# A change to a kernel

A Trainium2 kernel in raw Bass. Each change is traced through the code before it is run; then its result is given, and at the end why.

## The inputs

The reference program's inputs, by name, type and shape:

~~~text
L0_attn_hidden_states: float32 [4, 1024, 128]
L0_attn_w_q: float32 [1024, 128]
L0_attn_w_k: float32 [256, 128]
L0_attn_w_v: float32 [256, 128]
L0_attn_w_o: float32 [128, 1024]
L0_attn_w_kgen: float32 [3, 128]
L0_attn_b_kgen: float32 [3]
L0_attn_w_conv: float32 [128, 1, 3]
L0_attn_b_conv: float32 [128]
L0_ffn_Wr: float32 [128, 8]
L0_ffn_br: float32 [8]
L0_ffn_W1: float32 [8, 128, 512]
L0_ffn_b1: float32 [8, 512]
L0_ffn_W2: float32 [8, 512, 128]
L0_ffn_b2: float32 [8, 128]
L1_attn_Wqkv: float32 [1536, 128]
L1_attn_Wo: float32 [128, 512]
L1_ffn_router_w: float32 [128, 16]
L1_ffn_router_b: float32 [16]
L1_ffn_w1: float32 [16, 128, 256]
L1_ffn_b1: float32 [16, 256]
L1_ffn_w2: float32 [16, 256, 128]
L1_ffn_b2: float32 [16, 128]
~~~

## The kernel

This version passes the check below. Parts that the changes do not touch are left out, as marked.

~~~python
from contextlib import ExitStack
import numpy as np
import concourse.bass as bass
from concourse import mybir
F32, BF16, F16, U32 = (mybir.dt.float32, mybir.dt.bfloat16, mybir.dt.float16, mybir.dt.uint32)
ALU = mybir.AluOpType
ACT = mybir.ActivationFunctionType
AX = mybir.AxisListType.X
P = 128
BANK = 512
START = 1
PLACES = 2
EPS = 1e-5
def gated_layers(nc, x_in, w_q, w_k, w_v, w_o, w_kgen, b_kgen, w_conv, b_conv,
                 wr0, br0, w1_0, b1_0, w2_0, b2_0, w_qkv, w_o1, wr1, br1, w1_1, b1_1, w2_1, b2_1,
                 pos_t, out):
    B, S, C = x_in.shape
    D = 64
    NH = w_q.shape[0] // D
    NKV = w_k.shape[0] // D
    REP = NH // NKV
    T = S // P
    NT = B * T
    HALF = T // 2
    NCH = S // D
# ... lines 26 to 30 left out
    SCALE = float(D) ** -0.5
    MASKED = -1e30
    F16_MAX = 65504.0
    names = [("q", w_q), ("k", w_k), ("v", w_v), ("o", w_o), ("qkv", w_qkv), ("o1", w_o1)]
    col, n = {}, 0
    for name, w in names:
        col[name] = n
        n += w.shape[0] * w.shape[1] // C
    WCOLS = n
    ctx = ExitStack()
    with ctx:
        def sb(name, shape, dt=F32):
            return ctx.enter_context(nc.sbuf_tensor(name, shape, dt))
        def sem(name):
            return ctx.enter_context(nc.semaphore(name))
        ps = ctx.enter_context(nc.psum_tensor("ps", [P, 8, BANK], F32))
        x_sb = sb("x_sb", [P, NT, C])
        xnt = sb("xnt", [P, B, S + 2])
        big1 = sb("big1", [P, 2, 8, BANK])
        big2 = sb("big2", [P, T, NH * D])
        wt = sb("wt", [P, WCOLS])
        hcur = sb("hcur", [P, S])
        hcur_odd = sb("hcur_odd", [P, S])
        big3 = sb("big3", [P, 8, BANK])
        kst = sb("kst", [P, NKV, S], F16)
        kst2 = sb("kst2", [P, NKV, S], F16)
        vbd = sb("vbd", [P, NKV, T, OC])
        qhi = [sb(f"qhi{i}", [P, S], F16) for i in range(2)]
        q2 = [sb(f"q2{i}", [P, S], F16) for i in range(2)]
        wq_dup = [sb(f"wq_dup{i}", [P, P]) for i in range(2)]
        wk_dup = sb("wk_dup", [P, NKV, P])
        spare = big3[:].rearrange("p a b -> p (a b)")
        weighted_sb = [spare[:, i * S:(i + 1) * S].rearrange("p (a b) -> p a b", b=D) for i in range(2)]
        ident = sb("ident", [P, P])
# ... lines 65 to 73 stand in the diff
        att_t = [sb(f"att_t{i}", [P, 8, P]) for i in range(2)]
        prod = [sb(f"prod{i}", [P, C]) for i in range(2)]
        stat = sb("stat", [P, 4, NT])
# ... lines 77 to 106 left out
        def named(*names):
            return [sem(name) for name in names]
# ... lines 109 to 114 left out
        dve_step, centered, squared, var_ready, std_ready, normed, xt_psum, xt_copied = named(
            "dve_step", "centered", "squared", "var_ready", "std_ready", "normed", "xt_psum", "xt_copied")
        ctx_ready, dyn_psum, sig_ready, gate_psum, route_psum, route_ready = named(
# ... lines 118 to 127 stand in the diff
            "pv_psum", "o_ready", "y_psum", "prod_ready", "x_ready")
        logits_psum, shifted, r_exp, share_ready, st_psum1, e_ready1 = named(
# ... lines 130 to 145 left out
        flat2 = big2[:].rearrange("p a b -> p (a b)")
# ... lines 147 to 176 left out
        PART_TILES = (0, 1, 2, HALF)
        UNITS = [[(0, blk) for blk in range(HALF)], [(1, blk) for blk in range(T)]]
# ... lines 179 to 185 stand in the diff
        w2e = experts[:, 1].rearrange("p b (n c) -> p b n c", c=C)
        b2e = att_t[0][0:1, 0:B, :]
# ... lines 188 to 221 stand in the diff
            eng.wait_ge(signal, tally[0])
        def each_head1(eng, b, do):
            with eng.Fori(0, NH1 // 2 - 1) as g:
                for p in range(2):
                    do(b * NH1 + g * 2 + p, g * 2 + p, p, 3)
            for p in range(2):
                do(b * NH1 + NH1 - 2 + p, NH1 - 2 + p, p, 1 - p)
# ... lines 229 to 236 left out
        def _(sp):
# ... lines 238 to 240 left out
            for name, w in names:
                dst = wraw[:, col[name]:col[name] + w.shape[0] * w.shape[1] // C]
# ... lines 243 to 253 left out
            sp.dma_start(br0_sb[:], br0.rearrange("(a e) -> a e", a=1)).then_inc(small_loaded, 16)
            sp.dma_start(wr1_sb[:], wr1).then_inc(pos_loaded, 16)
            sp.dma_start(br1_sb[:], br1.rearrange("(a e) -> a e", a=1).to_broadcast([P, E1])).then_inc(pos_loaded, 16)
            sp.dma_start(b2_sb[:], b2_1).then_inc(pos_loaded, 16)
            for f in range(F1 // P):
                sp.dma_start(b1_sb[:, f, :], b1_1[:, f * P:(f + 1) * P].rearrange("e p -> p e"),
                             allow_slow_non_contiguous=True).then_inc(pos_loaded, 16)
            sp.wait_ge(var_ready, B)
            sp.wait_ge(route_ready, 1)
            for b in range(B):
                e = sp.value_load(route_idx[0:1, b, 0:1], min_val=0, max_val=E0 - 1)
                sp.dma_start(w1e[:, b, :], w1_0[e]).then_inc(expert_loaded[b], 16)
                sp.dma_start(w2e[:, b], w2_0[e].rearrange("(n p) c -> p n c", p=P)).then_inc(expert_loaded[b], 16)
# ... lines 267 to 273 stand in the diff
            sp.dma_start(up_w, w1_1.rearrange("e c f -> c e f")).then_inc(experts_loaded, 16)
            for f in range(F1 // P):
                sp.dma_start(down_w[:, :, f, :], w2_1[:, f * P:(f + 1) * P, :].rearrange("e p c -> p e c")).then_inc(experts_loaded, 16)
            for b in range(B):
                sp.wait_ge(x1_ready, (b + 1) * T)
                sp.dma_start(out[b].rearrange("(t p) c -> p t c", p=P),
                             x_sb[:, b * T:(b + 1) * T, :]).then_inc(stored, 16)
            sp.wait_ge(stored, 16 * B)
        @block.gpsimd
        def _(pool):
# ... lines 284 to 305 left out
            last.then_inc(wk_ready, 1)
            def permute(b):
                pool.wait_ge(conv_ready, b + 1)
                if b:
                    pool.wait_ge(v_psum, b * NKV)
                nc.gpsimd.tensor_copy(hperm.rearrange("p (u c r) -> p c u r", u=U, c=NCH),
                                      hcurs[b % 2][:].rearrange("p (c u r) -> p c u r", u=U, c=NCH)).then_inc(perm_ready, 1)
# ... lines 313 to 344 stand in the diff
            nc.gpsimd.memset(carry[:, :, 0:1], 0.0).then_inc(masks_ready, 1)
            pool.wait_ge(acc_ready, PLACES * 4 + NT // 4 * E1 * 4)
            chain(pool_step, nc.gpsimd.memset(kst2[D:P, 0:2, :], 0.0), pool, step)
            chain(pool_step, nc.gpsimd.memset(kst2[MROWS, 0:2, :], 1.0), pool, step)
# ... lines 349 to 366 left out
        def _(act):
# ... lines 368 to 389 left out
            def gated(b):
                def hidden(u):
# ... lines 392 to 396 left out
                    act.wait_ge(f1_psum, b * U + u + 1)
                    nc.scalar.activation(hmids[b % 2][:, f, half * BANK:(half + 1) * BANK], ps[:, 4 + u % 2, :], ACT.Relu,
                                         bias=b1e[:, b, f:f + 1]).then_inc(f1_ready, 1)
                def gate_tile(t):
                    act.wait_ge(f2_psum, (b - 1) * T + t + 1)
                    nc.scalar.activation(g_all[:, (b - 1) * T + t, :], ps[:, 2 + t % 2, 0:C], ACT.Silu).then_inc(g_ready, 1)
                for i in range(U):
                    if b < B:
                        hidden(i)
                    if b > 0:
# ... lines 407 to 481 stand in the diff
                act.wait_ge(xt_copied, B * W1B + (b + 1) * W1B)
                nc.scalar.copy(x_hi[:, b * S:(b + 1) * S], xnt[:, b, 1:S + 1]).then_inc(x_hi_ready, 1)
# ... lines 484 to 486 left out
            nc.scalar.copy(up_hi, up_w).then_inc(w_hi_ready, 1)
            nc.scalar.copy(down_hi, down_w).then_inc(w_hi_ready, 1)
            for u in range(NT // 4):
# ... lines 490 to 492 left out
                nc.scalar.copy(att_t[u % 2][0:E1, 0:4, :].rearrange("p a b -> p (a b)"), ps[0:E1, u % 2, :]).then_inc(ct_ready, 1)
# ... lines 494 to 509 left out
            with act.Fori(0, B) as b:
# ... lines 511 to 513 left out
                def leading(H, p, i):
                    which, half = PARTS[i]
                    cols = slice(half * BANK, (half + 1) * BANK)
# ... lines 517 to 522 left out
                def max_rows1(H, p, half):
                    act.wait_ge(mt1_psum, START + H * 2 + half + 1)
                    for t in range(HALF):
                        c0 = half * BANK + t * P
                        last = nc.scalar.copy(q2[p][MROWS, c0:c0 + P], mt_ps[32 * t:32 * t + 32, :])
                    last.then_inc(mt1_ready, 1)
                def exps1(H, units, tiles_done=None):
                    for half, blk in units:
# ... lines 531 to 534 left out
                        c0 = unit_cols(half, blk)
# ... lines 536 to 560 left out
        def _(dve):
# ... lines 562 to 568 left out
            def do(ins):
                chain(dve_step, ins, dve, step)
            dve.wait_ge(ident_ready, 1)
            do(nc.vector.tensor_copy(ident_h[:], ident[:]))
            do(nc.vector.tensor_reduce(row_chunk[:], ident[:].rearrange("p (s c) -> p c s", c=16), AX, ALU.add))
            nc.vector.tensor_copy(ident_f16[:], ident[:])
            for i in range(2):
                nc.vector.tensor_reduce(chunk_rows[:, i * 16:(i + 1) * 16], ident[:].rearrange("p (c r) -> p c r", c=16), AX,
                                        ALU.add)
# ... lines 578 to 586 stand in the diff
            def norm_dve(L):
                bs = lambda b: slice(b * T, (b + 1) * T)
                for b in range(B):
                    if L == 0:
                        dve.wait_ge(x_loaded[b], 16)
                    do(nc.vector.tensor_reduce(stat[:, 0, bs(b)], x_sb[:, bs(b), :], AX, ALU.add))
                    do(nc.vector.tensor_scalar(stat[:, 1, bs(b)], stat[:, 0, bs(b)], 1.0 / C, None, ALU.mult))
                    nc.vector.tensor_tensor(xn[:, bs(b), :], x_sb[:, bs(b), :], wide(stat[:, 1, bs(b)], C),
                                            ALU.subtract).then_inc(centered, 1)
# ... lines 596 to 624 left out
            def convolve(b, k):
                wg, hc = lambda k: conv_wg[:, b, k:k + 1], hcurs[b % 2]
                if k == 0:
                    if b >= 2:
                        dve.wait_ge(perm_ready, b - 1)
                        dve.wait_ge(q_psum, (b - 1) * NH)
                    nc.vector.tensor_scalar(hc[:], xnt[:, b, 1:S + 1], wg(1), wg(3), ALU.mult,
                                            ALU.add).then_inc(conv_step, 1)
                else:
                    dve.wait_ge(conv_step, b * 2 + k)
                    first = 0 if k == 1 else 2
                    nc.vector.scalar_tensor_tensor(out=hc[:], in0=xnt[:, b, first:first + S], scalar=wg(first),
# ... lines 637 to 713 stand in the diff
                dve.wait_ge(x_hi_ready, b + 1)
                nc.vector.tensor_tensor(x_lo[:, b * S:(b + 1) * S], xnt[:, b, 1:S + 1], x_hi[:, b * S:(b + 1) * S],
                                        ALU.subtract).then_inc(x_lo_ready, 1)
# ... lines 717 to 723 left out
            nc.vector.tensor_tensor(rt[0], rt[0], wide(row, E1), ALU.subtract).then_inc(shifted, 1)
# ... lines 725 to 758 left out
            def chunk(k, more):
                for e in range(E1):
# ... lines 761 to 763 left out
                    for t in range(4):
# ... lines 765 to 767 left out
                        dst = whole if e == E1 - 1 else acc[:, t, :]
# ... lines 769 to 778 left out
            with dve.Fori(0, B) as b:
                nc.vector.tensor_copy(hcur[:], xnt[:, b, 1:S + 1]).then_inc(h1_ready, 1)
                def add_positions(H, i):
                    which, half = PARTS[i]
                    cols = slice(half * BANK, (half + 1) * BANK)
# ... lines 784 to 787 left out
                def rest(H, p, i):
                    which, half = PARTS[i]
                    cols = slice(half * BANK, (half + 1) * BANK)
# ... lines 791 to 849 left out
        def _(pe):
# ... lines 851 to 884 left out
            def gated(b):
# ... lines 886 to 894 left out
                def gate_tile(t):
                    n, hm = (b - 1) * T + t, hmids[(b - 1) % 2]
                    if t == 0:
                        pe.wait_ge(f1_ready, b * U)
# ... lines 899 to 903 left out
                    nc.tensor.matmul(ps[:, 2 + t % 2, 0:C], ones_row[:], b2e[:, b - 1, :], start=False,
                                     stop=True).then_inc(f2_psum, 1)
                for i in range(U):
                    if b < B:
                        hidden(i)
                    if b > 0:
# ... lines 910 to 965 stand in the diff
                    pe.wait_ge(q_ready, h + 1)
# ... lines 967 to 1066 stand in the diff
            tile = lambda n: xnt[:, n // T, 1 + n % T * P:1 + (n % T + 1) * P]
            for n in range(NT):
                last = nc.tensor.matmul(ps[:, 6, n * E1:(n + 1) * E1], tile(n), wr1_sb[:], start=True, stop=True)
# ... lines 1070 to 1091 left out
            def up(k, e, wait=True):
                for f in range(F1 // P):
                    if wait:
                        pe.wait_ge(up_ready, (k * E1 + e) * 2 + f - 3)
                    dst = ps[:, 2 * (e % 2) + f, :]
# ... lines 1097 to 1101 left out
            def down(k, e):
# ... lines 1103 to 1105 left out
                for t in range(4):
                    dst = ps[:, 4 + e % 2, t * C:(t + 1) * C]
# ... lines 1108 to 1128 left out
            with pe.Fori(0, B) as b:
                pe.wait_ge(h1_ready, b + 1)
                for t in range(T):
                    if t >= 2:
                        pe.wait_ge(v1_ready, b * T + t - 1)
                    wv = wt[:, col["qkv"]:col["qkv"] + NH1 * 3 * D].rearrange("p (h d) -> p h d", h=NH1)
# ... lines 1135 to 1159 left out
                def turned_scores1(H, p, units, first=False):
                    for half, blk in units:
                        u = H * NU + unit_index(half, blk)
                        c0 = unit_cols(half, blk)
# ... lines 1164 to 1167 left out
                        dst = ps[:, unit_bank1(half, blk), c0:BANK]
# ... lines 1169 to 1266 left out
~~~

## The check

Each version is built for the chip and then run in the instruction-level simulator with its race detector on. The run must end, and the outputs must be finite and agree with the reference within bounds. A version can fail by a data race, a semaphore race, a deadlock, NaN or inf, wrong values, a read of memory that it has not written, or a refusal by the build. The simulator fills memory that was never written with NaN and refuses most reads of bytes that still belong to an earlier tile.

## Change 1, to the kernel above

~~~diff
--- before.py
+++ after.py
@@ -65,9 +65,8 @@
         ident_h = sb("ident_h", [P, P], BF16)
         row_chunk = sb("row_chunk", [P, 16])
         ident_f16 = sb("ident_f16", [P, P], F16)
-        negm = [sb(f"negm_{i}", [P, HALF, 16]) for i in range(2)]
-        mhls = [sb(f"mhl{i}", [P, HALF, 32], F16) for i in range(2)]
-        mhl = mhls[0]
+        negm = [sb(f"negm_{i}", [P, HALF, 32]) for i in range(2)]
+        mhl = sb("mhl", [P, HALF, 32], F16)
         chunk_rows = sb("chunk_rows", [P, 32])
         row_chunks = sb("row_chunks", [P, 4, P])
         zinv = sb("zinv", [P, P])
@@ -118,10 +117,10 @@
             "ctx_ready", "dyn_psum", "sig_ready", "gate_psum", "route_psum", "route_ready")
         conv_ready, conv_step = named("conv_ready", "conv_step")
         f1_psum, f1_ready, f2_psum, g_ready = named("f1_psum", "f1_ready", "f2_psum", "g_ready")
-        wk_ready, perm_ready, k_psum, k_hi, k_ready, v_psum, v_ready, q_psum, q_hi, q_ready = named(
-            "wk_ready", "perm_ready", "k_psum", "k_hi", "k_ready", "v_psum", "v_ready", "q_psum", "q_hi", "q_ready")
-        s_psum, s_max, mhi_ready, m_ready, mt_psum, mt_ready = named(
-            "s_psum", "s_max", "mhi_ready", "m_ready", "mt_psum", "mt_ready")
+        wk_ready, perm_ready, k_psum, k_hi, k_ready, v_psum, v_ready, q_psum, q_copied, q_hi, q_ready = named(
+            "wk_ready", "perm_ready", "k_psum", "k_hi", "k_ready", "v_psum", "v_ready", "q_psum", "q_copied", "q_hi",
+            "q_ready")
+        s_psum, s_max, mt_psum, mt_ready = named("s_psum", "s_max", "mt_psum", "mt_ready")
         st_psum, e_ready, sum_step, sum_ready, z_psum, zinv_ready, zb_psum, p_ready = named(
             "st_psum", "e_ready", "sum_step", "sum_ready", "z_psum", "zinv_ready", "zb_psum", "p_ready")
         pv_psum, o_ready, y_psum, prod_ready, x_ready = named(
@@ -179,7 +178,10 @@
         xn = big1[:].rearrange("p a b c -> p (a b c)")[:, 0:NT * C].rearrange("p (t c) -> p t c", c=C)
         sq = big1[:].rearrange("p a b c -> p (a b c)")[:, NT * C:2 * NT * C].rearrange("p (t c) -> p t c", c=C)
         wraw = big2[:].rearrange("p a b -> p (a b)")[:, 0:WCOLS]
-        outs = flat2.rearrange("p (f q) -> p f q", f=NH // 2)
+        fourth_region = flat2[:, 0:T * BANK].rearrange("p (u q) -> p u q", q=BANK)
+        V = flat2[:, T * BANK:T * BANK + NKV * T * D].rearrange("p (g u d) -> p g u d", g=NKV, d=D)
+        outs = flat2[:, 12 * BANK:14 * BANK].rearrange("p (a q) -> p a q", a=2)
+        q_whole = flat2[:, 14 * BANK:16 * BANK].rearrange("p (a q) -> p a q", a=2)
         hmids = [w.rearrange("p (f t) -> p f t", f=F0 // P) for w in (spare, flat2[:, 0:F0 // P * S])]
         experts = flat1[:, NT * C:NT * C + 2 * B * F0].rearrange("p (w b f) -> p w b f", w=2, b=B)
         w1e = experts[:, 0]
@@ -188,34 +190,38 @@
         g_all = vbd[:].rearrange("p k t c -> p (k t c)")[:, 0:NT * C].rearrange("p (t c) -> p t c", c=C)
         hcurs = [hcur, hcur_odd]
         hperm = pos2
-        V = kst[:, 2:4, :].rearrange("p a b -> p (a b)").bitcast(F32).rearrange("p (a u d) -> p a u d", a=2, d=D)
-        q_whole = kst2[:, 2:4, :].rearrange("p a b -> p (a b)").bitcast(F32).rearrange("p (a q) -> p a q", a=2)
-        sums = [w[:].rearrange("p (a f) c -> p a (f c)", a=2) for w in att_t]
+        sums = [w[:].rearrange("p f c -> p (f c)")[:, 0:BANK] for w in att_t]
         SLOTS = B * NH * 2
         U = S // P
         MROWS = slice(D, D + 32)
         mt_ps = ps[:, 7, :].bitcast(F16)[:, 0:P]
+        turned = ps[:, 7, 0:P]
+        z_ps = ps[:, 7, P:2 * P]
         s_ps = ps[:, 0:2, :].rearrange("p a b -> p (a b)")
         W1B = S // BANK
         def wide(ap, n):
             shape = list(ap.shape) + [n]
             return ap.unsqueeze(len(ap.shape)).to_broadcast(shape)
         def head_of(h):
-            pair = h // 4 % (NH // 2)
-            return h // (2 * NH), 2 * pair + h % 2, pair // (REP // 2), h // 2 % 2
-        def group_of(h):
-            return h // (4 * REP // 2)
+            pair = h // 2 % (NH // 2)
+            return h // (4 * NH // 2), 2 * pair + h % 2, pair // (REP // 2), h // NH % 2
         def weights_of(h):
-            return big1[:, 1] if h % 2 else (big1[:, 0], big3[:])[h // 2 % 2]
+            return (big1[:, 0], big1[:, 1], big3[:], fourth_region)[h % 4]
         def q_place(h):
             return h % 4 // 2, slice(h % 2 * BANK, (h % 2 + 1) * BANK)
-        def key_part(h):
-            return h % 8 - 4 if h % 8 in (4, 5) and 0 <= h // 8 + 1 < B * NKV else None
-        def takes_values(h):
-            return h % 8 == 6 and 0 <= h // 8 + 1 < B * NKV
-        def output_tiles(h):
-            b, o = h // (2 * NH) - 1, h % (2 * NH)
-            return (b, 2 * o) if o < HALF and 0 <= b < B else None
+        SHARED = {1: ("key", 2, 1), 3: ("value", 1, 0), 5: ("key", 3, 0), 7: ("key", 3, 1), 9: ("value", 2, 0),
+                  11: ("value", 3, 0), 21: ("key", 0, 0), 23: ("key", 0, 1), 25: ("key", 1, 0), 27: ("key", 1, 1),
+                  29: ("value", 0, 0), 31: ("key", 2, 0)}
+        def shared_of(h):
+            if h % (2 * NH) not in SHARED:
+                return None
+            what, g, i = SHARED[h % (2 * NH)]
+            b = h // (2 * NH) + (1 if h % (2 * NH) > NH else 0)
+            return (what, b, g, i) if 0 <= b < B else None
+        def pair_asked(h):
+            return h // 2 + 2 if h % 2 == 0 and 0 <= h // 2 + 2 < SLOTS // 2 else None
+        def pair_left(h):
+            return h // 2 - 2 if 0 <= h // 2 - 2 < SLOTS // 2 else None
         def chain(signal, ins, eng, tally):
             tally[0] += 1
             ins.then_inc(signal, 1)
@@ -267,7 +273,7 @@
                 sp.dma_start(b1e[:, b, :], b1_0[e].rearrange("(n p) -> p n", p=P),
                              allow_slow_non_contiguous=True).then_inc(expert_loaded[b], 16)
                 sp.dma_start(b2e[:, b, :], b2_0[e].rearrange("(a c) -> a c", a=1)).then_inc(expert_loaded[b], 16)
-            sp.wait_ge(x_ready, B * T)
+            sp.wait_ge(x_ready, B * 2)
             sp.dma_start(pos2[0:D, :], pos_t).then_inc(pos_loaded, 16)
             sp.dma_start(pos2[D:P, :], pos_t).then_inc(pos_loaded, 16)
             sp.wait_ge(xt_psum, 2 * B * W1B)
@@ -313,32 +319,29 @@
             def q_rest(h):
                 i, cols = q_place(h)
                 pool.wait_ge(q_hi, h + 1)
+                if h >= 4:
+                    pool.wait_ge(st_psum, (h - 3) * U)
                 nc.gpsimd.tensor_tensor(q2[i][0:D, cols], q_whole[0:D, h % 2], qhi[i][0:D, cols],
                                         ALU.subtract).then_inc(q_ready, 1)
-            def sum_units(h):
+            def sum_units(h, units):
                 e, w = weights_of(h), sums[h % 2]
-                if h >= 2:
-                    pool.wait_ge(z_psum, h - 1)
-                pool.wait_ge(e_ready, h * U + 4)
-                nc.gpsimd.tensor_tensor(w, e[:, 0:2], e[:, 2:4], ALU.add).then_inc(sum_step, 1)
-                pool.wait_ge(e_ready, h * U + 6)
-                pool.wait_ge(sum_step, h * 4 + 1)
-                nc.gpsimd.tensor_tensor(w, w, e[:, 4:6], ALU.add).then_inc(sum_step, 1)
-                pool.wait_ge(sum_step, h * 4 + 2)
-                nc.gpsimd.tensor_tensor(w[:, 0], w[:, 0], w[:, 1], ALU.add).then_inc(sum_step, 1)
-                pool.wait_ge(e_ready, h * U + 7)
-                pool.wait_ge(sum_step, h * 4 + 3)
-                nc.gpsimd.tensor_tensor(w[:, 0], w[:, 0], e[:, 6], ALU.add).then_inc(sum_step, 1)
-                pool.wait_ge(e_ready, h * U + 8)
-                pool.wait_ge(sum_step, h * 4 + 4)
-                nc.gpsimd.tensor_tensor(w[:, 0], w[:, 0], e[:, 7], ALU.add).then_inc(sum_ready, 1)
+                for u in units:
+                    if u == 1 and h >= 2:
+                        pool.wait_ge(z_psum, h - 1)
+                    pool.wait_ge(e_ready, h * U + u + 1)
+                    if u > 1:
+                        pool.wait_ge(sum_step, h * (U - 2) + u - 1)
+                    last = nc.gpsimd.tensor_tensor(w, e[:, 0] if u == 1 else w, e[:, u], ALU.add)
+                    last.then_inc(sum_step if u < U - 1 else sum_ready, 1)
             permute(0)
             for h in range(-4, SLOTS):
-                if 0 <= h + 2 < SLOTS:
-                    q_rest(h + 2)
                 if h >= 0:
-                    sum_units(h)
-                if h > 0 and h % (2 * NH) == 2 * NH - 5 and h < SLOTS - 8:
+                    sum_units(h, range(1, 3))
+                if 0 <= h + 3 < SLOTS:
+                    q_rest(h + 3)
+                if h >= 0:
+                    sum_units(h, range(3, U))
+                if h % (2 * NH) == NH + 2 and h // (2 * NH) + 1 < B and h > 0:
                     permute(h // (2 * NH) + 1)
             pool.wait_ge(pv_psum, SLOTS // 2 * U)
             chain(pool_step, nc.gpsimd.memset(carry[:], 1.0), pool, step)
@@ -407,75 +410,76 @@
                         gate_tile(i)
             for b in range(B + 1):
                 gated(b)
+            def whole_queries(k):
+                act.wait_ge(q_psum, k + 1)
+                if k:
+                    act.wait_ge(q_ready, 2 * k)
+                    act.wait_ge(q_hi, 2 * k)
+                nc.scalar.mul(q_whole[0:D, 0], ps[0:D, 7, :], SCALE)
+                nc.scalar.mul(q_whole[0:D, 1], ps[D:P, 7, :], SCALE).then_inc(q_copied, 1)
             def q_leading(h):
                 i, cols = q_place(h)
-                rows = slice(h % 2 * D, (h % 2 + 1) * D)
-                act.wait_ge(q_psum, h // 2 + 1)
-                if h >= 2:
-                    act.wait_ge(q_ready, h - 1)
+                act.wait_ge(q_copied, h // 2 + 1)
                 if h >= 4:
+                    act.wait_ge(q_ready, h - 3)
                     act.wait_ge(st_psum, (h - 3) * U)
-                nc.scalar.mul(q_whole[0:D, h % 2], ps[rows, 6, :], SCALE)
-                nc.scalar.mul(qhi[i][0:D, cols], ps[rows, 6, :], SCALE)
-                nc.scalar.mul(qhi[i][D:P, cols], ps[rows, 6, :], SCALE).then_inc(q_hi, 1)
+                nc.scalar.copy(qhi[i][0:D, cols], q_whole[0:D, h % 2])
+                nc.scalar.copy(qhi[i][D:P, cols], q_whole[0:D, h % 2]).then_inc(q_hi, 1)
             def max_rows(h):
                 i, cols = q_place(h)
                 act.wait_ge(mt_psum, h + 1)
+                if h >= 4:
+                    act.wait_ge(st_psum, (h - 3) * U)
                 for t in range(HALF):
                     c0 = cols.start + t * P
-                    last = nc.scalar.copy(q2[i][MROWS, c0:c0 + P], mt_ps[32 * t:32 * t + 32, :])
+                    last = nc.scalar.mul(q2[i][MROWS, c0:c0 + P], turned[32 * t:32 * t + 32, :], 0.5)
                 last.then_inc(mt_ready, 1)
             def exps(h, units):
                 for u in units:
                     act.wait_ge(st_psum, h * U + u + 1)
-                    if h % 2 and h >= 3:
-                        act.wait_ge(pv_psum, (h // 2 - 1) * U + u + 1)
-                    if not h % 2 and h >= 4:
+                    if h >= 4:
                         act.wait_ge(pv_psum, (h // 2 - 2) * U + u + 1)
                     nc.scalar.activation(weights_of(h)[:, u, :], ps[:, 2 + u % 2, :], ACT.Exp).then_inc(e_ready, 1)
-            def copy_keys(h):
-                G, i = group_of(h) + 1, key_part(h)
-                cols = slice(i * BANK, (i + 1) * BANK)
-                act.wait_ge(k_psum, G * W1B + i + 1)
-                if i == 0 and G >= 2:
-                    act.wait_ge(st_psum, (G - 1) * 8 * U)
-                nc.scalar.copy(kst[:, G % 2, cols], ps[:, 7, :])
-                nc.scalar.copy(kst2[0:D, G % 2, cols], ps[0:D, 7, :]).then_inc(k_hi, 1)
-            def copy_values(h):
-                G = group_of(h) + 1
-                act.wait_ge(v_psum, G + 1)
-                if G >= 2:
-                    act.wait_ge(pv_psum, (G - 1) * 4 * U)
-                nc.scalar.copy(V[:, G % 2].rearrange("p u d -> p (u d)"), ps[:, 7, :]).then_inc(v_ready, 1)
+            def copy_shared(h):
+                what, b, g, i = shared_of(h)
+                if what == "key":
+                    cols = slice(i * BANK, (i + 1) * BANK)
+                    act.wait_ge(k_psum, (b * NKV + g) * W1B + i + 1)
+                    if b:
+                        act.wait_ge(st_psum, ((b - 1) * 2 * NH + NH + 4 * g + 4) * U)
+                    nc.scalar.copy(kst[:, g, cols], ps[:, 7, :])
+                    nc.scalar.copy(kst2[0:D, g, cols], ps[0:D, 7, :]).then_inc(k_hi, 1)
+                else:
+                    act.wait_ge(v_psum, b * NKV + g + 1)
+                    if b:
+                        act.wait_ge(pv_psum, ((b - 1) * NH + NH // 2 + 2 * g + 2) * U)
+                    nc.scalar.copy(V[:, g].rearrange("p u d -> p (u d)"), ps[:, 7, :]).then_inc(v_ready, 1)
             def output(k):
-                b, head, g, s_half = head_of(2 * k)
                 act.wait_ge(pv_psum, (k + 1) * U)
-                if b and k % NH == 0:
-                    act.wait_ge(y_psum, b * T - HALF)
-                if b and k % NH == 1:
-                    act.wait_ge(y_psum, b * T)
-                nc.scalar.mul(outs[:, head // 2, s_half * BANK:(s_half + 1) * BANK], ps[:, 4, :],
-                              1.0 / (NCH + 1e-9)).then_inc(o_ready, 1)
-            for h in range(-4, SLOTS + 2):
+                if k >= 2:
+                    act.wait_ge(y_psum, k - 1)
+                nc.scalar.mul(outs[:, k % 2], ps[:, 4, :], 1.0 / (NCH + 1e-9)).then_inc(o_ready, 1)
+            for h in range(-11, SLOTS + 4):
+                here = 0 <= h < SLOTS
+                if here:
+                    exps(h, range(0, 1))
+                if 0 <= h + 3 < SLOTS:
+                    q_leading(h + 3)
+                if here:
+                    exps(h, range(1, 3))
                 if 0 <= h + 1 < SLOTS:
                     max_rows(h + 1)
-                if 0 <= h < SLOTS:
-                    exps(h, range(0, 3))
-                if key_part(h) is not None:
-                    copy_keys(h)
-                if takes_values(h):
-                    copy_values(h)
-                if 0 <= h < SLOTS:
-                    exps(h, range(3, 5))
-                if h % 2 and h >= 3:
-                    output((h - 3) // 2)
-                if 0 <= h < SLOTS:
-                    exps(h, range(5, 7))
-                if 0 <= h + 3 < SLOTS and h % 2:
-                    q_leading(h + 3)
-                if 0 <= h + 3 < SLOTS and not h % 2:
-                    q_leading(h + 3)
-                if 0 <= h < SLOTS:
+                if here:
+                    exps(h, range(3, 6))
+                if h % 2 == 0 and pair_left(h) is not None:
+                    output(pair_left(h))
+                if here:
+                    exps(h, range(6, 7))
+                if pair_asked(h) is not None:
+                    whole_queries(pair_asked(h))
+                if shared_of(h) is not None:
+                    copy_shared(h)
+                if here:
                     exps(h, range(7, 8))
             norm_act(1)
             for b in range(B):
@@ -578,9 +582,12 @@
             for j in range(4):
                 last = nc.vector.tensor_copy(row_chunks[:, j, :].rearrange("p (c r) -> p c r", c=16),
                                              wide(ident[:, 32 * j:32 * j + 16], P // 16))
+            for i in range(2):
+                last = nc.vector.memset(negm[i][:], 0.0)
             last.then_inc(chunks_ready, 1)
+            do(nc.vector.tensor_scalar(row_chunk[:], row_chunk[:], 2.0, None, ALU.mult))
             dve.wait_ge(zeros_ready, 1)
-            for kv in range(2):
+            for kv in range(NKV):
                 last = nc.vector.tensor_copy(kst2[MROWS, kv, :].rearrange("p (u c r) -> p u c r", u=U, c=NCH),
                                              wide(row_chunk[MROWS, :].unsqueeze(1).to_broadcast([32, U, NCH]), P // NCH))
             last.then_inc(spread_ready, 1)
@@ -637,77 +644,66 @@
                                                    in1=hc[:], op0=ALU.mult,
                                                    op1=ALU.add).then_inc(conv_step if k == 1 else conv_ready, 1)
             def keys_rest(h):
-                G, i = group_of(h) + 1, key_part(h)
+                what, b, g, i = shared_of(h)
+                if what != "key":
+                    return
                 cols = slice(i * BANK, (i + 1) * BANK)
-                dve.wait_ge(k_hi, G * W1B + i + 1)
-                nc.vector.tensor_tensor(kst[D:P, G % 2, cols], ps[D:P, 7, :], kst[D:P, G % 2, cols],
+                dve.wait_ge(k_hi, (b * NKV + g) * W1B + i + 1)
+                nc.vector.tensor_tensor(kst[D:P, g, cols], ps[D:P, 7, :], kst[D:P, g, cols],
                                         ALU.subtract).then_inc(k_ready, 1)
             def maxima(h, t):
                 dve.wait_ge(s_psum, h * HALF + t + 1)
                 if t == 0 and h >= 2:
-                    dve.wait_ge(m_ready, h - 1)
-                nc.vector.tensor_reduce(negm[h % 2][:, t, :], s_ps.rearrange("p (u c r) -> p c u r", u=U, c=NCH),
+                    dve.wait_ge(mt_psum, h - 1)
+                nc.vector.tensor_reduce(negm[h % 2][:, t, 0:16], s_ps.rearrange("p (u c r) -> p c u r", u=U, c=NCH),
                                         mybir.AxisListType.XY, ALU.max, negate=True).then_inc(s_max, 1)
-            def split_maxima(h):
-                hl = mhls[h % 2]
-                dve.wait_ge(s_max, (h + 1) * HALF)
-                if h >= 2:
-                    dve.wait_ge(mt_psum, h - 1)
-                nc.vector.tensor_scalar(hl[:, :, 0:16], negm[h % 2][:], F16_MAX, -F16_MAX, ALU.min,
-                                        ALU.max).then_inc(mhi_ready, 1)
-                dve.wait_ge(mhi_ready, h + 1)
-                nc.vector.tensor_tensor(hl[:, :, 16:32], negm[h % 2][:], hl[:, :, 0:16], ALU.subtract).then_inc(m_ready, 1)
             def invert(h):
                 dve.wait_ge(z_psum, h + 1)
                 if h:
                     dve.wait_ge(zb_psum, h)
-                nc.vector.reciprocal(zinv[:], ps[:, 5, 0:P]).then_inc(zinv_ready, 1)
+                nc.vector.reciprocal(zinv[:], z_ps).then_inc(zinv_ready, 1)
             def normalize(h, i):
                 e = weights_of(h)[:, 2 * i:2 * i + 2, :]
-                if i == 0:
-                    dve.wait_ge(zb_psum, h + 1)
+                dve.wait_ge(zb_psum, h + 1)
                 nc.vector.tensor_tensor(e, e, ps[:, 5, :].unsqueeze(1).to_broadcast([P, 2, BANK]),
                                         ALU.mult).then_inc(p_ready, 1)
-            def add_gated(h):
-                b, first = output_tiles(h)
-                for t in range(first, first + 2):
-                    n = b * T + t
-                    dve.wait_ge(y_psum, b * T + first + 2)
-                    nc.vector.tensor_tensor(prod[t % 2][:], ps[:, 7, t % 2 * C:(t % 2 + 1) * C], g_all[:, n, :],
-                                            ALU.mult).then_inc(prod_ready, 1)
-                    dve.wait_ge(prod_ready, n + 1)
-                    nc.vector.tensor_tensor(x_sb[:, n, :], x_sb[:, n, :], prod[t % 2][:], ALU.add).then_inc(x_ready, 1)
+            def add_gated(n):
+                tiles = slice(n * HALF, (n + 1) * HALF)
+                dve.wait_ge(y_psum, (n + 1) * NH // 2)
+                nc.vector.tensor_tensor(g_all[:, tiles, :], ps[:, 6, :].rearrange("p (t c) -> p t c", c=C),
+                                        g_all[:, tiles, :], ALU.mult).then_inc(prod_ready, 1)
+                dve.wait_ge(prod_ready, n + 1)
+                nc.vector.tensor_tensor(x_sb[:, tiles, :], x_sb[:, tiles, :], g_all[:, tiles, :], ALU.add).then_inc(x_ready, 1)
             for k in range(3):
                 convolve(0, k)
             dve.wait_ge(g_ready, NT)
-            for h in range(-4, SLOTS + 4):
-                more, late = 0 <= h + 2 < SLOTS, 0 <= h - 1 < SLOTS
+            for h in range(-11, SLOTS + 6):
+                more, late, later = 0 <= h + 2 < SLOTS, 0 <= h - 1 < SLOTS, 0 <= h - 2 < SLOTS
                 if more:
                     maxima(h + 2, 0)
+                if later:
+                    normalize(h - 2, 2)
+                if more:
+                    maxima(h + 2, 1)
                 if late:
                     invert(h - 1)
+                if later:
+                    normalize(h - 2, 3)
                 if more:
-                    maxima(h + 2, 1)
-                if key_part(h) is not None:
-                    keys_rest(h)
-                if output_tiles(h) is not None:
-                    add_gated(h)
+                    maxima(h + 2, 2)
+                if h % 2 and pair_left(h) is not None and pair_left(h) % (NH // 2) == NH // 2 - 1:
+                    add_gated(pair_left(h) // (NH // 2))
+                if 0 < h < SLOTS - 2 * NH and h % (2 * NH) in range(NH - 3, NH):
+                    convolve(h // (2 * NH) + 1, h % (2 * NH) - NH + 3)
                 if late:
                     normalize(h - 1, 0)
-                    normalize(h - 1, 1)
-                if more:
-                    maxima(h + 2, 2)
-                if late:
-                    normalize(h - 1, 2)
                 if more:
                     maxima(h + 2, 3)
+                if shared_of(h) is not None:
+                    keys_rest(h)
                 if late:
-                    normalize(h - 1, 3)
-                if more:
-                    split_maxima(h + 2)
-                if 0 < h < SLOTS - 8 and h % (2 * NH) in range(2 * NH - 8, 2 * NH - 5):
-                    convolve(h // (2 * NH) + 1, h % (2 * NH) - 2 * NH + 8)
-            dve.wait_ge(x_ready, B * T)
+                    normalize(h - 1, 1)
+            dve.wait_ge(x_ready, B * 2)
             norm_dve(1)
             do(nc.vector.memset(mhl[:], 0.0))
             for b in range(B):
@@ -910,56 +906,67 @@
                         gate_tile(i)
             for b in range(B + 1):
                 gated(b)
-            def project_keys(h):
-                G, i = group_of(h) + 1, key_part(h)
-                if i == 0:
-                    pe.wait_ge(perm_ready, G // NKV + 1)
+            def bank_free(h):
+                for s in (h - 1, h - 2):
+                    if pair_asked(s) is not None:
+                        pe.wait_ge(q_copied, pair_asked(s) + 1)
+                        break
+                for s in (h - 1, h - 2, h - 3, h - 4):
+                    if shared_of(s) is not None:
+                        what, b, g, i = shared_of(s)
+                        if what == "key":
+                            pe.wait_ge(k_ready, (b * NKV + g) * W1B + i + 1)
+                        else:
+                            pe.wait_ge(v_ready, b * NKV + g + 1)
+                        break
+            def bank_turned(h):
+                if 0 <= h + 1 < SLOTS:
+                    pe.wait_ge(mt_ready, h + 2)
+                if 0 <= h - 1 < SLOTS:
+                    pe.wait_ge(zinv_ready, h)
+            def project_shared(h):
+                what, b, g, i = shared_of(h)
+                bank_free(h)
+                bank_turned(h)
+                pe.wait_ge(perm_ready, b + 1)
+                if what == "key":
+                    nc.tensor.matmul(ps[:, 7, :], wk_dup[:, g, :], hperm[:, i * BANK:(i + 1) * BANK], start=True,
+                                     stop=True).then_inc(k_psum, 1)
                 else:
-                    pe.wait_ge(k_ready, G * W1B + 1)
-                nc.tensor.matmul(ps[:, 7, :], wk_dup[:, G % NKV, :], hperm[:, i * BANK:(i + 1) * BANK], start=True,
-                                 stop=True).then_inc(k_psum, 1)
-            def project_values(h):
-                G = group_of(h) + 1
-                wv = wt[:, col["v"] + G % NKV * D:col["v"] + (G % NKV + 1) * D]
-                for u in range(U):
-                    last = nc.tensor.matmul(ps[:, 7, u * D:(u + 1) * D], hperm[:, u * P:(u + 1) * P], wv, start=True,
-                                            stop=True)
-                last.then_inc(v_psum, 1)
-            def queries(k):
-                b, head, g, s_half = head_of(2 * k)
+                    wv = wt[:, col["v"] + g * D:col["v"] + (g + 1) * D]
+                    for u in range(U):
+                        last = nc.tensor.matmul(ps[:, 7, u * D:(u + 1) * D], hperm[:, u * P:(u + 1) * P], wv, start=True,
+                                                stop=True)
+                    last.then_inc(v_psum, 1)
+            def queries(h):
+                k = pair_asked(h)
+                b, head, g, half = head_of(2 * k)
+                bank_free(h)
+                bank_turned(h)
                 pe.wait_ge(conv_ready, b + 1)
-                if k:
-                    pe.wait_ge(q_hi, 2 * k)
-                nc.tensor.matmul(ps[:, 6, :], wt[:, col["q"] + head * D:col["q"] + (head + 2) * D],
-                                 hcurs[b % 2][:, s_half * BANK:(s_half + 1) * BANK], start=True,
+                nc.tensor.matmul(ps[:, 7, :], wt[:, col["q"] + head * D:col["q"] + (head + 2) * D],
+                                 hcurs[b % 2][:, half * BANK:(half + 1) * BANK], start=True,
                                  stop=True).then_inc(q_psum, 1)
             def scores(h, t):
-                G = group_of(h)
+                b, head, g, half = head_of(h)
                 i, cols = q_place(h)
                 if t == 0:
                     pe.wait_ge(q_hi, h + 1)
-                    pe.wait_ge(k_ready, (G + 1) * W1B)
+                    pe.wait_ge(k_ready, (b * NKV + g + 1) * W1B)
                 if h or t:
                     pe.wait_ge(s_max, h * HALF + t)
                 for c in range(W1B):
                     last = nc.tensor.matmul(ps[:, c, :], qhi[i][:, cols.start + t * P:cols.start + (t + 1) * P],
-                                            kst[:, G % 2, c * BANK:(c + 1) * BANK], start=True, stop=True)
+                                            kst[:, g, c * BANK:(c + 1) * BANK], start=True, stop=True)
                 last.then_inc(s_psum, 1)
             def turn_maxima(h):
-                pe.wait_ge(m_ready, h + 1)
+                pe.wait_ge(s_max, (h + 1) * HALF)
                 if h:
                     pe.wait_ge(mt_ready, h)
-                before = h - 2
-                if key_part(before) is not None:
-                    pe.wait_ge(k_ready, (group_of(before) + 1) * W1B + key_part(before) + 1)
-                if takes_values(before):
-                    pe.wait_ge(v_ready, group_of(before) + 2)
-                if output_tiles(before) is not None:
-                    b, first = output_tiles(before)
-                    pe.wait_ge(prod_ready, b * T + first + 2)
-                nc.tensor.transpose(mt_ps, mhls[h % 2][:].rearrange("p a b -> p (a b)"), ident_f16[:]).then_inc(mt_psum, 1)
+                bank_free(h - 1)
+                nc.tensor.transpose(turned, negm[h % 2][:].rearrange("p a b -> p (a b)"), ident[:]).then_inc(mt_psum, 1)
             def turned_scores(h, u):
-                G = group_of(h)
+                g = head_of(h)[2]
                 i, cols = q_place(h)
                 if u == 0:
                     pe.wait_ge(mt_ready, h + 1)
@@ -967,100 +974,96 @@
                 if h * U + u >= 2:
                     pe.wait_ge(e_ready, h * U + u - 1)
                 dst = ps[:, 2 + u % 2, :]
-                nc.tensor.matmul(dst, kst[:, G % 2, u * P:(u + 1) * P], qhi[i][:, cols], start=True, stop=False)
-                nc.tensor.matmul(dst, kst2[:, G % 2, u * P:(u + 1) * P], q2[i][:, cols], start=False,
+                nc.tensor.matmul(dst, kst[:, g, u * P:(u + 1) * P], qhi[i][:, cols], start=True, stop=False)
+                nc.tensor.matmul(dst, kst2[:, g, u * P:(u + 1) * P], q2[i][:, cols], start=False,
                                  stop=True).then_inc(st_psum, 1)
             def sum_chunks(h):
                 pe.wait_ge(sum_ready, h + 1)
                 if h:
-                    pe.wait_ge(p_ready, h * 4)
+                    pe.wait_ge(zinv_ready, h)
+                bank_free(h + 1)
                 for j in range(4):
-                    last = nc.tensor.matmul(ps[32 * j:32 * j + 32, 5, 0:P], chunk_rows[:], sums[h % 2][:, 0, j * P:(j + 1) * P],
+                    last = nc.tensor.matmul(ps[32 * j:32 * j + 32, 7, P:2 * P], chunk_rows[:], sums[h % 2][:, j * P:(j + 1) * P],
                                             start=True, stop=True)
                 last.then_inc(z_psum, 1)
             def spread_inverse(h):
                 pe.wait_ge(zinv_ready, h + 1)
+                if h:
+                    pe.wait_ge(p_ready, h * 4)
                 for j in range(4):
                     last = nc.tensor.matmul(ps[:, 5, j * P:(j + 1) * P], row_chunks[:, j, :], zinv[:], start=True, stop=True)
                 last.then_inc(zb_psum, 1)
-            def products(k, units):
-                G = group_of(2 * k)
-                for u in units:
-                    if u == 0:
-                        pe.wait_ge(v_ready, G + 1)
-                        if k:
-                            pe.wait_ge(o_ready, k)
-                    if u % 2 == 0:
-                        pe.wait_ge(p_ready, (2 * k + 1) * 4 + u // 2 + 1)
-                    for m in range(2):
-                        last = nc.tensor.matmul(ps[m * D:(m + 1) * D, 4, :], V[:, G % 2, u, :],
-                                                weights_of(2 * k + m)[:, u, :], start=(u == 0), stop=(u == U - 1))
-                    last.then_inc(pv_psum, 1)
-            def project_output(h):
-                b, first = output_tiles(h)
-                pe.wait_ge(o_ready, (b + 1) * NH - (1 if first < HALF else 0))
-                pe.wait_ge(mt_ready, min(h + 2, SLOTS))
-                if first:
-                    pe.wait_ge(prod_ready, b * T + first)
-                for t in range(first, first + 2):
-                    for f in range(NH // 2):
-                        last = nc.tensor.matmul(ps[:, 7, t % 2 * C:(t % 2 + 1) * C], outs[:, f, t * P:(t + 1) * P],
-                                                wt[:, col["o"] + f * P:col["o"] + (f + 1) * P],
-                                                start=(f == 0), stop=(f == NH // 2 - 1))
-                    last.then_inc(y_psum, 1)
+            def products(k, u):
+                b, head, g, half = head_of(2 * k)
+                if u == 0:
+                    pe.wait_ge(v_ready, b * NKV + g + 1)
+                    if k:
+                        pe.wait_ge(o_ready, k)
+                pe.wait_ge(p_ready, (2 * k + 1) * 4 + u // 2 + 1)
+                for m in range(2):
+                    last = nc.tensor.matmul(ps[m * D:(m + 1) * D, 4, :], V[:, g, u, :], weights_of(2 * k + m)[:, u, :],
+                                            start=(u == 0), stop=(u == U - 1))
+                last.then_inc(pv_psum, 1)
+            def quarter(h, q):
+                k, u = (h // 2 - 2, 5 + q) if h % 2 == 0 and q < 3 else (h // 2 - 1, 0 if h % 2 == 0 else 1 + q)
+                if 0 <= k < SLOTS // 2:
+                    products(k, u)
+            def project_output(k):
+                f = k % (NH // 2)
+                pe.wait_ge(o_ready, k + 1)
+                if f == 0 and k:
+                    pe.wait_ge(prod_ready, k // (NH // 2))
+                for t in range(HALF):
+                    last = nc.tensor.matmul(ps[:, 6, t * C:(t + 1) * C], outs[:, k % 2, t * P:(t + 1) * P],
+                                            wt[:, col["o"] + f * P:col["o"] + (f + 1) * P],
+                                            start=(f == 0), stop=(f == NH // 2 - 1))
+                last.then_inc(y_psum, 1)
             pe.wait_ge(wk_ready, 1)
             pe.wait_ge(spread_ready, 1)
             pe.wait_ge(chunks_ready, 1)
             pe.wait_ge(zeros_ready, 1)
             pe.wait_ge(g_ready, NT)
-            for h in range(-4, SLOTS + 4):
+            for h in range(-11, SLOTS + 6):
                 here, more, late = 0 <= h < SLOTS, 0 <= h + 2 < SLOTS, 0 <= h - 1 < SLOTS
+                if here:
+                    turned_scores(h, 0)
+                quarter(h, 0)
+                if more:
+                    scores(h + 2, 1)
+                if here:
+                    turned_scores(h, 1)
                 if 0 <= h + 1 < SLOTS:
                     turn_maxima(h + 1)
-                if here:
-                    turned_scores(h, 0)
-                    turned_scores(h, 1)
-                if more:
-                    scores(h + 2, 0)
+                if h % 2 and pair_left(h) is not None:
+                    project_output(pair_left(h))
                 if here:
                     turned_scores(h, 2)
                 if late:
                     sum_chunks(h - 1)
-                if h % 2 and 3 <= h < SLOTS + 2:
-                    products((h - 3) // 2, range(4, U))
+                quarter(h, 1)
+                if more:
+                    scores(h + 2, 2)
                 if here:
                     turned_scores(h, 3)
+                    turned_scores(h, 4)
                 if late:
                     spread_inverse(h - 1)
                 if more:
-                    scores(h + 2, 1)
-                if here:
-                    turned_scores(h, 4)
-                if key_part(h) is not None or takes_values(h):
-                    if h >= 0:
-                        pe.wait_ge(mt_ready, h + 2)
-                    if key_part(h) is not None:
-                        project_keys(h)
-                    else:
-                        if h < 0:
-                            pe.wait_ge(k_ready, W1B)
-                        project_values(h)
-                if output_tiles(h) is not None:
-                    project_output(h)
+                    scores(h + 2, 3)
                 if here:
                     turned_scores(h, 5)
-                if more:
-                    scores(h + 2, 2)
-                if 0 <= h + 3 < SLOTS and h % 2:
-                    queries((h + 3) // 2)
+                quarter(h, 2)
                 if here:
                     turned_scores(h, 6)
-                if more:
-                    scores(h + 2, 3)
+                if pair_asked(h) is not None:
+                    queries(h)
+                if shared_of(h) is not None:
+                    project_shared(h)
+                if 0 <= h + 3 < SLOTS:
+                    scores(h + 3, 0)
                 if here:
                     turned_scores(h, 7)
-                if not h % 2 and 2 <= h < SLOTS + 2:
-                    products((h - 2) // 2, range(0, 4))
+                quarter(h, 3)
             norm_pe(1)
             pe.wait_ge(xt_copied, 2 * B * W1B)
             pe.wait_ge(pos_loaded, 16 * 7)
~~~

### Trace

1. The diff, in order.
 - Buffers: `negm` widens to 32 columns, and `mhl` becomes one tile.
 - Semaphores: `mhi_ready` and `m_ready` go, and `q_copied` arrives.
 - Views: `fourth_region`, `V`, `outs` and `q_whole` are cut from `flat2`; `turned` and `z_ps` from PSUM bank 7.
 - Helpers: `head_of`, `weights_of`, `SHARED`, `pair_asked`, `pair_left`.
 - SP: waits `x_ready` to `B * 2`.
 - Pool: `q_rest`, `sum_units` unit by unit, permute at `NH + 2`.
 - ACT: `whole_queries`, `q_leading`, `max_rows` times 0.5, `copy_shared`, `output`.
 - DVE: memset of `negm`, `row_chunk` doubled, `kst2` spread over NKV, `add_gated` on bank 6.
 - PE: `bank_free`, `bank_turned`, `project_shared`, `queries`, z in bank 7, `quarter`, `project_output` per pair into bank 6.

2. Shapes. The printed indices fit U = 8, S = 1024, T = 8, HALF = 4, C = 128, NH = 16, NKV = 4, and `2 * NH` = 32. Then `flat2` has 8192 columns, 16 banks' worth: `fourth_region` takes 0-7, `V` (4*8*64 = 2048) 8-11, `outs` 12-13, `q_whole` 14-15. They are disjoint and in bounds. `hmids[1]`, at F0//P = 4, covers 0-4095, only `fourth_region`. Its PE reads end before the gate activations, which ACT finishes before any slot's exp.

3. Shared projections. h = -11, -9, -7, -5 give keys (0,0), (0,1), (1,0), (1,1); -3 value 0; -1 and 1 key 2; 3 value 1; 5 and 7 key 3; 9 and 11 values 2 and 3. The order matches `(b * NKV + g) * W1B + i + 1`. At h = 21 key 0 of the next batch waits for `st_psum` of slots through 19, its last use in `half` 1. `scores(8, 0)`, issued at h = 5, needs `k_ready` 6, supplied at h = 1. Value 3 at h = 43 waits for all 16 pairs; the last unit issues at h = 34. These close.

4. Does the query chain deadlock? At h = 0, ACT's `whole_queries(2)` needs `q_ready` 4, from Pool's `q_rest(3)` in its iteration 0, which follows `e_ready` 3 and `q_hi` 4. ACT has already issued `exps(0, 0..2)` and `q_leading(3)`. PE's `queries(0)` needs `mt_ready` 2, from `max_rows(1)`, earlier in ACT's iteration. `scores(3, 0)` needs `s_max` 12, from `maxima(2, 3)`, after `scores(2, 3)` on PE. No cycle appears. At the start, `queries(-4)` gives pair 0, copied at ACT -4, used by `q_leading(0)` at -3 and `scores(0, 0)` at -3.

5. Maxima. `negm` columns 16-31 are zero by memset, under `chunks_ready`. `turned` is fp32 and transposed by fp32 `ident`. `max_rows` halves; `row_chunk` doubled through `do` restores the factor in `kst2`. One offset serves the numerator and its sum, so rounding to fp16 cancels. Rows 96-127 of `kst2[:, 2:4]` depend on the initial Pool fill, whose lines are left out; no verdict rests on it.

6. Bank 7 between `turned` and z. PE iteration h issues `turn_maxima(h + 1)`, `turned_scores(h, 2)`, then `sum_chunks(h - 1)`. Is ACT's `max_rows(h + 1)` read finished before `sum_chunks` writes columns 128-255 of the same bank? The waits are `sum_ready` h, `zinv_ready` h-1 and `bank_free(h)`. `sum_ready` rests on `exps(h - 1, 7)`, while `max_rows(h + 1)` follows `exps(h, 2)`. Nothing orders the two. The bytes are disjoint, but the Trainium skill's PSUM page makes a bank and quadrant the unit of collision. In time, the Pool sum may end before or after the maxima copies, so a caught conflict is possible.

7. The output projection. Old code finished one tile's group, `f` 0 to 7, before the next tile started. The new function runs once per pair, with `f = k % (NH // 2)`, and inside it:
 `for t in range(HALF): last = nc.tensor.matmul(ps[:, 6, t * C:(t + 1) * C], ..., start=(f == 0), stop=(f == NH // 2 - 1))`.
 Bank 6 therefore holds four groups open at once, over the same 128 partitions, columns 0-127, 128-255, 256-383 and 384-511. Does each keep its partial sum?

8. By hand. k = 0, f = 0: t = 0 starts, clears the bank's written bits, writes its 128 columns and sets their bits. t = 1 also has start True; the same page states that a first matmul clears the bits of the whole 2 KiB bank on the quadrants it writes. So tile 0's bits are cleared, its data kept. t = 2 and t = 3 clear again. After k = 0 only columns 384-511 have bits set.
 k = 1, f = 1, start False: t = 0 finds clear bits and overwrites, so pair 0's contribution to tile 0 is gone. Tiles 1 and 2 lose it likewise; tile 3 accumulates. From k = 2 to 7 all bits are set and sums are right. At k = 8, f = 0 again, and the loss repeats. No other matmul writes bank 6 in this loop, so nothing repairs the bits.

9. Is the loss visible? `add_gated(0)` waits `y_psum` 8, multiplies bank 6 by `g_all` and adds to `x_sb`. Three tiles in every four miss one head pair of eight. The values remain finite, and they pass through layer 1 to `out`.

10. Pairing of `outs`: `output(k)` waits `y_psum` k-1 before reusing slot k % 2, and the head order is `f` = pair, matching the `w_o` column. `prod_ready` k//8 guards reuse of bank 6 at f = 0. `x_ready` reaches `B * 2`, as waited for. These hold.

11. Weighing. The lost partial sum happens on every schedule, from the first group onward. The unordered bank 7 pair could be reported earlier if the detector works by bank rather than by bytes, so it is the second candidate. The forecast is wrong finite values from overwritten `f == 0` products in bank 6.

Verdict before the run: it gives wrong values (chance of passing: 8 in 100).

### Result

The version failed with a data race.

~~~text
PsumBankConflict: PSUM bank conflict (core 0): PE WRITE(ps) and the earlier Activation READ(ps) both use PSUM bank 7, partitions 0-31, and nothing orders them: the earlier instruction is Activation instruction #137 and engine PE is only synchronized with Activation instructions through #132.
Prior Instruction I-3678 : ACT Activation wait:S[mt_psum]>=3 out=[dt.float16@q21_set+65536:[[1024, 32], [1, 128]]] in=[dt.float32@ps_set+3584:[[4096, 32], [1, 128]], 0, 0.5, 0] func=ActivationFunctionType.Identity 
Current Instruction I-14746 :  PE Matmult wait:S[k_ready]>=5 out=[dt.float32@ps_set+3712:[[4096, 32], [1, 128]]] in=[dt.float32@att_t0_set:[[1024, 128], [1, 128]], dt.float32@chunk_rows_set:[[32, 128], [1, 32]]] start_tensor_calc=True stop_tensor_calc=True tile_size=(128, 32) tile_position=(0, 0) 
~~~

## Trying a fix

Step 6 found it: `mt_psum` >= 3 marks `max_rows(2)`; `k_ready` >= 5 and offset 3712 mark `sum_chunks(0)`. That write must wait for `mt_ready` 3, clamped at SLOTS in the tail. Step 8's separate bank 6 fault needs one start per bank.

~~~diff
--- before.py
+++ after.py
@@ -983,4 +983,5 @@
                     pe.wait_ge(zinv_ready, h)
                 bank_free(h + 1)
+                pe.wait_ge(mt_ready, min(h + 3, SLOTS))
                 for j in range(4):
                     last = nc.tensor.matmul(ps[32 * j:32 * j + 32, 7, P:2 * P], chunk_rows[:], sums[h % 2][:, j * P:(j + 1) * P],
@@ -1017,5 +1018,5 @@
                     last = nc.tensor.matmul(ps[:, 6, t * C:(t + 1) * C], outs[:, k % 2, t * P:(t + 1) * P],
                                             wt[:, col["o"] + f * P:col["o"] + (f + 1) * P],
-                                            start=(f == 0), stop=(f == NH // 2 - 1))
+                                            start=(f == 0 and t == 0), stop=(f == NH // 2 - 1))
                 last.then_inc(y_psum, 1)
             pe.wait_ge(wk_ready, 1)
~~~

The wait orders each z write after the maxima copies. Those copies need only `turn_maxima(h + 1)` and `turned_scores(h, 2)`, which PE issues before `sum_chunks(h - 1)`, so no cycle appears. In bank 6 one start clears all bits; the other three tiles overwrite at `f == 0`, then every tile accumulates. The remaining risk is an unprinted fill of rows 96-127 of `kst2[:, 2:4]`, which could bring NaN. Chance of passing: 77 in 100.

The patched version stopped with an error in the simulator.

~~~text
RuntimeError: I-16172: start=False matmul into ps outside an open accumulation group in that PSUM bank (none started, already stopped, or the data belongs to another group): missing start=True?
~~~

### A second try, on top of the first

The bank 7 conflict no longer shows; the first try's other edit fell short. The message names only I-16172 and `ps`, no columns, so the line is inferred: `project_output(0)` at t = 1, where `start=(f == 0 and t == 0)` is False. The group opened at t = 0 covers columns 0-127, and t = 1 writes 128-255. The written bits would give an overwrite there, but the check wants a group that covers the output. Four starts lose sums, as step 8 found, so one group must span the bank. A matmul with zero weights over all 512 columns can open it at `f == 0`, and another can close it after the last pair. `prod[0]`, which change 1 leaves idle in this loop, can hold the zeros; the finite `outs` tile serves as moving operand.

~~~diff
--- before.py
+++ after.py
@@ -678,4 +678,5 @@
                 convolve(0, k)
             dve.wait_ge(g_ready, NT)
+            nc.vector.memset(prod[0][:], 0.0)
             for h in range(-11, SLOTS + 6):
                 more, late, later = 0 <= h + 2 < SLOTS, 0 <= h - 1 < SLOTS, 0 <= h - 2 < SLOTS
@@ -1015,8 +1016,12 @@
                 if f == 0 and k:
                     pe.wait_ge(prod_ready, k // (NH // 2))
+                if f == 0:
+                    nc.tensor.matmul(ps[:, 6, :], prod[0][:], outs[:, k % 2], start=True, stop=False)
                 for t in range(HALF):
                     last = nc.tensor.matmul(ps[:, 6, t * C:(t + 1) * C], outs[:, k % 2, t * P:(t + 1) * P],
                                             wt[:, col["o"] + f * P:col["o"] + (f + 1) * P],
-                                            start=(f == 0 and t == 0), stop=(f == NH // 2 - 1))
+                                            start=False, stop=False)
+                if f == NH // 2 - 1:
+                    last = nc.tensor.matmul(ps[:, 6, :], prod[0][:], outs[:, k % 2], start=False, stop=True)
                 last.then_inc(y_psum, 1)
             pe.wait_ge(wk_ready, 1)
~~~

The opener writes zeros and sets every bit of bank 6, so all four tiles add from `f == 0`; the closer adds zero and carries the last `y_psum` count, which stays one per pair. PE sees the memset through `p_ready` before its first use. Remaining risks are how the check treats column slices of one open group, an earlier unprinted use of `prod`, and the unprinted fill of `kst2`. Chance of passing: 76 in 100.

The patched version passed the check.

The run confirms the wait and the bank 6 group together; neither was run alone, nor the patched version on a chip. Both faults are cured. The z write no longer overlaps the maxima copies, and each group of eight pairs gains two zero matmuls. The second try's "the check wants a group that covers the output" is false: by the count below, the early stop was refused. Adding `t == HALF - 1` to the first try's stop would be the smaller mend. The PSUM page of step 6 measures no effect of a stop on trn2. There the first try's bank 6 sums would already be right, and what the second try adds only satisfies the simulator's group check.

## Why change 1 failed

The deciding rule, from the Trainium skill's PSUM page and the message, is ordering by bank and quadrant, not by bytes. The kernel before the change kept z in bank 5, away from `mt_ps`.

Bank 6 has two rules. A start clears the written bits of the whole bank, so only the first tile may start; the others overwrite at `f == 0`. The simulator's group also belongs to the bank: the first stop closes it. The first try kept `stop=(f == NH // 2 - 1)` in all four tiles, so at pair 7 tile 0 stopped the group and tile 1 met "already stopped". Before the change each tile's group ended before the next began.

The second try placed this at pair 0. I-16172 lies 1426 past I-14746 of iteration 1: about 79 an iteration for pair 7, in iteration 19, against some 356 for pair 0, in iteration 5. The printed loop issues some 45 matmuls an iteration beside its waits, so pair 7 fits and pair 0 does not. The two numbers come from two versions, so this placing is inferred.

A chip is exposed to the bank 7 fault: the page measures a TensorE write beside a ScalarE read in one bank and quadrant as `PSUM_COLLISION` when they overlap, and the colliding reads mostly return wrong data.

The trace in hindsight. Step 11 went wrong. Step 6 had the exact pair and wrote "Nothing orders the two", then step 11 made it second, "if the detector works by bank rather than by bytes". The check lists a race detector, and the page of step 6 gives bank and quadrant as the unit. Step 6 also called the conflict only "possible" by timing; the ordering is missing in the code whatever the timing. On a chip the wrong sums of steps 7 to 9 would be seen only by comparing outputs. In the simulator steps 9 and 11 were wrong to expect finite values to reach `out`: change 1 has the same four stops, so by the group rule above it would have been refused by pair 7 at the latest. That was not run.

Those steps rest on a real second fault: `start=(f == 0)` in four tiles of bank 6 clears the other tiles' bits. The patched version opens and closes one group over the whole bank instead. The effect of the four starts on the outputs was not run, since the race ended the first run. Steps 7 and 8 did not ask what four stops do to one bank's group, which is what stopped the first try.

To carry over. When a change puts an access into a PSUM bank that another engine reads or writes on the same 32-partition quadrant, check that waits order the two, directly or through other engines, even where the columns are disjoint. Rank an unordered pair met early in the run above wrong values that only the final comparison shows. Where column slices of one bank accumulate in turns on the same quadrants, let only the first matmul start; the simulator also wants the stop on the last one only.
